# A change to a kernel

A Trainium2 kernel in raw Bass. Each change is traced through the code before it is run; then its result is given, and at the end why.

## The inputs

From the reference program:

~~~python
kernel_name = 'mk_decoder_postln_d2_seqx_r4_1a5188'
~~~

The reference program's inputs, by name, type and shape:

~~~text
x: float32 [8, 256, 256]
ctx_1024: float32 [8, 256, 256]
fside_BxSxS2_0: float32 [8, 256, 256]
mask_Bx1xSxS2_ik1: int32 [8, 1, 256, 256]
mask_Bx1xSxS2_bk0: bool [8, 1, 256, 256]
L0_attn_Wz: float32 [4, 256, 64]
L0_attn_bz: float32 [4, 64]
L0_attn_Wh: float32 [4, 256, 64]
L0_attn_bh: float32 [4, 64]
L0_attn_Wg: float32 [256, 256]
L0_attn_bg: float32 [256]
L0_xattn_Wq: float32 [256, 256]
L0_xattn_bq: float32 [256]
L0_xattn_Wk: float32 [256, 256]
L0_xattn_bk: float32 [256]
L0_xattn_Wv: float32 [256, 256]
L0_xattn_bv: float32 [256]
L0_xattn_Wo: float32 [256, 256]
L0_xattn_bo: float32 [256]
L0_ffn_weight: float32 [256, 256]
L0_ffn_gamma: float32 [256]
L0_ffn_beta: float32 [256]
L1_attn_Wq: float32 [256, 256]
L1_attn_bq: float32 [256]
L1_attn_Wk: float32 [256, 256]
L1_attn_bk: float32 [256]
L1_attn_Wv: float32 [256, 256]
L1_attn_bv: float32 [256]
L1_attn_Wo: float32 [256, 256]
L1_attn_bo: float32 [256]
L1_attn_rel_k: float32 [41, 16]
L1_attn_rel_v: float32 [41, 16]
L1_xattn_Wk: float32 [256, 256]
L1_xattn_bk: float32 [256]
L1_xattn_Wq: float32 [256, 256]
L1_xattn_bq: float32 [256]
L1_xattn_Wv: float32 [256, 256]
L1_xattn_bv: float32 [256]
L1_xattn_Wo: float32 [256, 256]
L1_xattn_bo: float32 [256]
L1_ffn_w_gate: int32 [768, 256]
L1_ffn_w_up: int32 [768, 256]
L1_ffn_w_down: int32 [256, 768]
~~~

## The kernel

This version passes the check below. Parts that the changes do not touch are left out, as marked.

~~~python
from contextlib import ExitStack
import concourse.bass as bass
import numpy as np
from concourse import mybir
F32 = mybir.dt.float32
BF16 = mybir.dt.bfloat16
I32 = mybir.dt.int32
U8 = mybir.dt.uint8
ALU = mybir.AluOpType
ACT = mybir.ActivationFunctionType
AX = mybir.AxisListType
RMAX = bass.bass_isa.ReduceOp.max
RADD = bass.bass_isa.ReduceOp.add
P = 128
B, S, D = 8, 256, 256
H, DH = 16, 16
HID = 768
FT = D // P
# ... lines 19 to 26 left out
VW = 32
NB = 2 * REL
RW = P + REL - 1
EW = P + RW
NPART = 15
NBAND = NPART + NB - 1
NSTEP = 14
PAD0 = NPART + REL - 1
BW = PAD0 + P + REL
COLS = ["bz0", "bz1", "bh0", "bh1", "bg0", "bg1", "x0_bq0", "x0_bq1", "x0_bk0", "x0_bk1",
        "sa_bq0", "sa_bq1", "sa_bk0", "sa_bk1", "x1_bq0", "x1_bq1", "x1_bk0", "x1_bk1",
        "rel_v_last",
        "x0_bv0", "x0_bv1", "sa_bv0", "sa_bv1", "x1_bv0", "x1_bv1"] + [f"head{i}" for i in range(8)] + ["half0", "half1"]
ROWS = ["x0_bo", "sa_bo", "x1_bo"]
WMATS = ["Wz", "Wh", "Wg", "x0_Wq", "x0_Wk", "x0_Wv", "x0_Wo", "ffn", "sa_Wq", "sa_Wk", "sa_Wv",
         "sa_Wo", "x1_Wq", "x1_Wk", "x1_Wv", "x1_Wo"]
def ge(eng, sem, value):
    if isinstance(value, int) and value <= 0:
        return
    eng.wait_ge(sem, value)
def hold(eng, sem, value):
    if isinstance(value, int) and value <= 0:
        return
    eng.wait_ge(sem, value)
    eng.nop(nofuse=True)
class Steps:
    def __init__(self, eng, sem, batch, per):
        self.eng, self.sem, self.start, self.per, self.n = eng, sem, batch * per, per, 0
    def __call__(self, ins):
        self.n += 1
        ins.then_inc(self.sem, 1)
    def wait(self):
        self.eng.wait_ge(self.sem, self.start + self.n)
    def hold(self):
        hold(self.eng, self.sem, self.start + self.n)
    def end(self):
        assert self.n == self.per, (self.n, self.per)
def decoder_kernel(nc, xT, ctxT, fside, mask0, mask1, wmats, cols_d, rows_d, gb, gate_up, down,
                   ident_d, rel_k_d, rel_v_d, mix_d, consts_d, out):
    ctx = ExitStack()
    with ctx:
        def sb(name, shape, dt=F32):
            return ctx.enter_context(nc.sbuf_tensor(name, shape, dt))
        def sem(name):
            return nc.alloc_semaphore(name)
        bank = [ctx.enter_context(nc.psum_tensor(f"bank{i}", [P, 512], F32)) for i in range(8)]
        x_feat = sb("x_feat", [P, FT, B * S])
        x_tok = sb("x_tok", [P, B, TT, D])
        c_feat = sb("c_feat", [P, FT, B * S])
        w_all_mats = sb("w_all_mats", [P, len(WMATS), FT, D])
        W = {n: w_all_mats[:, i, :, :] for i, n in enumerate(WMATS)}
        cols = sb("cols", [P, len(COLS)])
        rows = sb("rows", [1, len(ROWS) * D])
        ones = sb("ones", [1, P])
        ident = sb("ident", [P, P])
        neghalf = sb("neghalf", [P, TT])
        q_heads = sb("q_heads", [P, H // FT, FT, S])
        q_full = sb("q_full", [P, FT, S])
        q_par = sb("q_par", [P, 2, 2, FT, S])
        k_two = sb("k_two", [P, 2, FT, S])
        v_two = sb("v_two", [P, 2, TT, H, VW])
        Sx = sb("Sx", [P, 2, TT, S])
        Pr = sb("Pr", [P, 2, TT, S])
        mq = sb("mq", [P, 4, TT])
        mq_two = sb("mq_two", [P, 2, 4, TT])
        rl = sb("rl", [P, TT, H])
        at = sb("at", [P, TT, D])
        aT = sb("aT", [P, FT, S])
        bias_rep = sb("bias_rep", [P, D])
        y_sb = sb("y_sb", [P, TT, D])
        st = sb("st", [P, TT, 6])
        mv = sb("mv", [P, TT, 2])
        ve = sb("ve", [P, TT])
        rstd = sb("rstd", [P, TT])
        xn = sb("xn", [P, TT, D])
        def col(name):
            i = COLS.index(name)
            return cols[:, i:i + 1]
        def row(name):
            i = ROWS.index(name)
# ... lines 107 to 113 stand in the diff
        const_made = sem("const_made")
        skew = nc.dram_tensor("skew_scratch", (2, TT, H // 2, P, EW, 2), F32, kind="Internal").ap()
        values = nc.dram_tensor("context_values", (B, P, TT, H, VW), F32, kind="Internal").ap()
        band = nc.dram_tensor("band_scratch", (TT, H // 2, P, BW, 2), F32, kind="Internal").ap()
        affine = nc.dram_tensor("affine_rows", (B, P, TT, D), F32, kind="Internal").ap()
        def batch(t, b):
            return t[:, :, bass.ds(b * S, S)]
        def norm_begin(dve, sem_steps, b, y_ready, y_ready_at, y, with_residual, res_scale=None,
                       parts=(0, 1, 2)):
            step = Steps(dve, sem_steps, b, 4 if with_residual else 3)
            yv = y[:, :].rearrange("p (t f) -> p t f", t=TT)
            src = y_sb if with_residual else yv
            first = 1 if with_residual else 0
            if 0 in parts:
                ge(dve, y_ready, y_ready_at)
            if 0 not in parts:
                pass
            elif res_scale is not None:
                step(dve.scalar_tensor_tensor(out=y_sb[:, :, :], in0=yv, scalar=res_scale,
                                              in1=x_tok[:, b, :, :], op0=ALU.mult, op1=ALU.add))
            elif with_residual:
                step(dve.tensor_tensor(y_sb[:, :, :], yv, x_tok[:, b, :, :], ALU.add))
            if 1 in parts:
                step.n = first
                if with_residual:
                    step.wait()
                for t in range(TT):
                    last = dve.bn_stats(st[:, t, :], src[:, t, :])
                step(last)
            if 2 in parts:
                step.n = first + 1
                step.hold()
                for t in range(TT):
                    last = dve.bn_aggr(mv[:, t, :], st[:, t, :])
                step(last)
                step.wait()
                step(dve.tensor_scalar(ve[:, :], mv[:, :, 1], EPS, None, ALU.add))
                step.end()
        def norm_end(dve, rstd_ready, b, xn_ready, free_waits, y=y_sb):
            for s, v in free_waits:
                ge(dve, s, v)
            dve.wait_ge(rstd_ready, b + 1)
            for t in range(TT):
                last = dve.tensor_scalar(xn[:, t, :], y[:, t, :], mv[:, t, 0:1], rstd[:, t:t + 1],
                                         ALU.subtract, ALU.mult)
            last.then_inc(xn_ready, 1)
        def transpose_tiles(pe, dst, src, done):
            dv = dst[:, :].rearrange("p (f t) -> p f t", f=FT)
            for i in range(TT):
                for j in range(FT):
                    last = pe.transpose(dv[:, j, i * P:(i + 1) * P], src[:, i, j * P:(j + 1) * P],
                                        ident[:, :])
            last.then_inc(done, 1)
        def project_cols(pe, dst, w, rhs, done):
            for m in range(FT):
                for k in range(FT):
                    last = pe.matmul(dst[:, m * S:(m + 1) * S], w[:, k, m * P:(m + 1) * P],
                                     rhs[:, k, :], start=(k == 0), stop=(k == FT - 1))
            last.then_inc(done, 1)
        def project_rows(pe, dst, src, w, done):
            for t in range(TT):
                for k in range(FT):
                    last = pe.matmul(dst[:, t * D:(t + 1) * D], src[:, k, t * P:(t + 1) * P],
                                     w[:, k, :], start=(k == 0), stop=(k == FT - 1))
            last.then_inc(done, 1)
        def glu_weights():
            return (dist[:, 0, 0:6, :].rearrange("p h s -> p (h s)").rearrange("p (k n) -> p k n", k=FT),
                    dist[:, 0, 6:12, :].rearrange("p h s -> p (h s)").rearrange("p (k n) -> p k n", k=FT),
                    dist[:, 1, 0:6, :])
        dist = sb("dist", [P, TT, H, S])
        ones_w = sb("ones_w", [P, P])
        bnd = sb("bnd", [P, TT, H * NBAND])
        dist_pairs = dist[:, :, :, :].rearrange("p t h s -> p t (h s)")\
            .rearrange("p t (e s v) -> p t e s v", e=H // 2, v=2)
        rw = sb("rw", [P, TT, H // FT // 2, RW, 2])
        rel_all = sb("rel_all", [P, NREL])
        rel_blocks = sb("rel_blocks", [P, TT, H // FT * NB])
        mix_parts = rw[:, 0, :, :, :].rearrange("p e w v -> p (e w v)")[:, 0:4 * P].rearrange("p (i n) -> p i n", i=2)
        rel_parts = rw[0:2 * NBAND, 1, :, :, :].rearrange("p e w v -> p (e w v)")[:, 0:8 * P]\
            .rearrange("p (i n) -> p i n", i=2)
        mix = sb("mix", [P, 2 * P])
        rel_mix = xn[0:2 * NBAND, :, :].rearrange("p t f -> p (t f)")
        den = sb("den", [P, 2, TT, H])
        rl_wide = sb("rl_wide", [P, TT, D])
        consts = sb("consts", [P, S + 2 * TT * NPART + TT * NSTEP])
        ot_mask = consts[:, 0:S]
        part_mask = consts[:, S:S + 2 * TT * NPART].rearrange("p (t w) -> p t w", t=TT)
        steps = consts[:, S + 2 * TT * NPART:].rearrange("p (t w) -> p t w", t=TT)
        rel_in = sem("rel_in")
        glu_in = sem("glu_in")
        bias_area = sb("bias_area", [P, 4, TT, S])
        bias_f = bias_area[:, 0, :, :]
        bias_two = bias_area[:, 1:3, :, :]
        mask_i = bias_area[:, 3, :, :].bitcast(I32)
        mask_b = sb("mask_b", [P, TT, S], U8)
        qb = sb("qb", [P, FT])
        zeros_made = sem("zeros_made")
        skew_zeroed = sem("skew_zeroed")
        band_zeroed = sem("band_zeroed")
        gz_mm, gh_mm, gg_mm, gy_mm, gx_mm = (sem(f"gru_{n}_mm") for n in "zhgyx")
        g_tanh, g_za, g_gate, g_h, g_y = (sem(f"gru_{n}") for n in ("tanh", "za", "gate", "h", "yT"))
# ... lines 215 to 221 stand in the diff
        z_bank, h_bank, g_bank, xT_bank, y_bank = bank[0], bank[1], bank[2], bank[4], bank[6]
        y_rows = y_bank[:, :].rearrange("p (t f) -> p t f", t=TT)
        def z_product(pe, b):
            ge(pe, g_tanh, b)
            project_cols(pe, z_bank, W["Wz"], batch(x_feat, b), gz_mm)
        def h_product(pe, b):
            ge(pe, g_zsteps, 2 * b)
            project_cols(pe, h_bank, W["Wh"], batch(x_feat, b), gh_mm)
        def gate_product(pe, b):
            pe.wait_ge(g_h, b + 1)
            ge(pe, g_gate, b)
            project_cols(pe, g_bank, W["Wg"], hh, gg_mm)
        def turn_y(pe, t):
            pe.wait_ge(g_y, t + 1)
            ge(pe, g_xn, t)
            transpose_tiles(pe, y_bank, yT, gy_mm)
        def turn_xn(pe, t, to):
            pe.wait_ge(g_xn, t + 1)
            ge(pe, g_evac, t)
# ... lines 241 to 259 stand in the diff
            gate_product(pe, 1)
            z_product(pe, 3)
            turn_xn(pe, 0, xT_bank)
            h_product(pe, 3)
            turn_y(pe, 1)
            gate_product(pe, 2)
            with pe.Fori(3, B - 1) as b:
                z_product(pe, b + 1)
                turn_xn(pe, b - 2, xT_bank)
                h_product(pe, b + 1)
                turn_y(pe, b - 1)
                gate_product(pe, b)
        def z_tanh(act, b):
            act.wait_ge(gz_mm, b + 1)
            ge(act, g_zsteps, 2 * (b - 1) + 1)
            ge(act, g_za, b)
            for m in range(FT):
                last = act.activation(th[:, m, :], z_bank[:, m * S:(m + 1) * S],
                                      ACT.Tanh, bias=hbias[:, m:m + 1], scale=0.5)
            last.then_inc(g_tanh, 1)
        def keep_part(act, b):
            act.wait_ge(g_tanh, b + 1)
            ge(act, g_h, b)
            act.activation(za, th[:, :, :], ACT.Identity, bias=hbias[:, 4:5], scale=-0.5).then_inc(g_za, 1)
        def gate_tanh(act, b):
            act.wait_ge(gg_mm, b + 1)
            ge(act, g_y, b)
            for m in range(FT):
                last = act.activation(tg[:, m, :], g_bank[:, m * S:(m + 1) * S],
                                      ACT.Tanh, bias=hbias[:, 2 + m:3 + m], scale=0.5)
            last.then_inc(g_gate, 1)
        def copy_xn(act, t, src):
            hold(act, gx_mm, t + 1)
            act.activation(batch(x_feat, t), src[:, :].rearrange("p (f t) -> p f t", f=FT), ACT.Copy)\
                .then_inc(g_evac, 1)
        def gru_gates(act):
            act.dma_start(W["Wz"][:, :, :], wmats[0].rearrange("(k p) n -> p k n", p=P)).then_inc(loaded_wz, 16)
            act.dma_start(cols[:, :], cols_d).then_inc(loaded_small, 16)
            act.dma_start(rows[:, :], rows_d).then_inc(loaded_small, 16)
            act.dma_start(ident[:, :], ident_d).then_inc(loaded_small, 16)
            act.wait_ge(g_half, 1)
            z_tanh(act, 0)
            keep_part(act, 0)
            z_tanh(act, 1)
            keep_part(act, 1)
            gate_tanh(act, 0)
            z_tanh(act, 2)
            keep_part(act, 2)
            gate_tanh(act, 1)
            with act.Fori(2, B - 1) as b:
                z_tanh(act, b + 1)
                copy_xn(act, b - 2, xT_bank)
                keep_part(act, b + 1)
                gate_tanh(act, b)
        def gated_input(dve, b):
            step = Steps(dve, g_zsteps, b, 2)
            dve.wait_ge(g_tanh, b + 1)
            step(dve.tensor_scalar(zz[:, :, :], th[:, :, :], 0.5, 0.5, ALU.mult, ALU.add))
            step.wait()
            dve.wait_ge(gh_mm, b + 1)
            for m in range(FT):
                last = dve.scalar_tensor_tensor(
                    out=hb[:, m, :], in0=h_bank[:, m * S:(m + 1) * S],
                    scalar=cols[:, 2 + m:3 + m], in1=zz[:, m, :], op0=ALU.add, op1=ALU.mult)
            step(last)
            step.end()
        def gated_output(dve, t):
            step = Steps(dve, g_steps, t, 1)
            dve.wait_ge(g_gate, t + 1)
            ge(dve, gy_mm, t)
            step(dve.scalar_tensor_tensor(out=yT, in0=tg, scalar=1.0, in1=hh, op0=ALU.add, op1=ALU.mult))
            step.wait()
            dve.scalar_tensor_tensor(out=yT, in0=yT, scalar=0.5, in1=batch(x_feat, t),
                                     op0=ALU.mult, op1=ALU.add).then_inc(g_y, 1)
            step.end()
        def scan(dve, b):
            dve.wait_ge(g_zsteps, 2 * b + 2)
            dve.wait_ge(g_za, b + 1)
            ge(dve, gg_mm, b)
            for m in range(FT):
                last = dve.tensor_tensor_scan(hh[:, m, :], za[:, m, :], hb[:, m, :], 0.0, ALU.mult, ALU.add)
            last.then_inc(g_h, 1)
        def gru_norm_begin(dve, t):
            norm_begin(dve, g_stat, t, gy_mm, t + 1, y_bank, False)
        def gru_norm_end(dve, t):
            norm_end(dve, g_rstd, t, g_xn, [(gx_mm, t), (g_kept, t)], y_rows)
        x0_prep, x0_bv_wide = sem("x0_prep"), sem("x0_bv_wide")
        def x0_constants(dve):
            qc = cols[:, COLS.index("x0_bq0"):COLS.index("x0_bq0") + 2]
            dve.tensor_scalar(qb[:, 0:2], qc, INV_SCALE, None, ALU.mult).then_inc(x0_prep, 1)
            for m in range(FT):
                wide = dve.tensor_scalar(aT[:, m, 0:P], ones_w[:, 0:P], col(f"x0_bv{m}"),
                                         None, ALU.mult)
            wide.then_inc(x0_bv_wide, 1)
            dve.memset(v_two[:, :, :, :, DH + 1:VW], 0.0)
            dve.memset(v_two[:, :, :, :, DH:DH + 1], 1.0)
        def gru_scans(dve):
            dve.memset(ones_w[:, :], 1.0).then_inc(const_made, 1)
            dve.memset(ones[:, :], 1.0).then_inc(const_made, 1)
            dve.memset(neghalf[:, :], -0.5).then_inc(const_made, 1)
            dve.memset(hbias[:, 4:5], 0.5)
            dve.wait_ge(loaded_small, 48)
            dve.tensor_scalar(hbias[:, 0:2], cols[:, 0:2], 0.5, None, ALU.mult)
# ... lines 363 to 380 stand in the diff
                gated_output(dve, b - 1)
                scan(dve, b)
                gru_norm_begin(dve, b - 1)
        def gru_inverse(pool, t):
            pool.wait_ge(g_stat, 3 * (t + 1))
            pool.tensor_tensor(rstd[:, :], ve[:, :], neghalf[:, :], ALU.pow).then_inc(g_rstd, 1)
        def gru_keep(pool, t):
            hold(pool, g_xn, t + 1)
            pool.tensor_copy(x_tok[:, t, :, :], xn[:, :, :]).then_inc(g_kept, 1)
        def gru_inverses(pool):
            pool.memset(dist[:, 1, :, :], 0.0).then_inc(zeros_made, 1)
            pool.wait_ge(const_made, 3)
            with pool.Fori(0, B - 3) as b:
                gru_inverse(pool, b)
                gru_keep(pool, b)
# ... lines 396 to 404 stand in the diff
                sp.dma_start(c_feat[:, k, :], ctxT[k * P:(k + 1) * P, :]).then_inc(loaded_c, 16)
            sp.dma_start(rel_all[:, :], rel_k_d).then_inc(rel_in, 16)
            sp.dma_start(rel_parts, rel_v_d.rearrange("i p n -> p i n")).then_inc(rel_in, 16)
            sp.dma_start(mix_parts, mix_d.rearrange("i p n -> p i n")).then_inc(rel_in, 16)
            sp.dma_start(consts[:, :], consts_d).then_inc(rel_in, 16)
        norm_gb = bnd[:, 0, 0:2 * D].rearrange("p (i d) -> p i d", i=2)
        wneg, absw, wmask = q_full[:, :, :], Pr[:, 0, :, 0:S], Pr[:, 1, :, 0:S]
        W_ffn = W["ffn"]
        wst = sb("w_stats", [P, 3])
        sc = sb("ffn_scalars", [P, 6])
        amax = sb("amax", [P, B])
        pmax = sb("pmax", [P, 2])
        f_st = sb("ffn_st", [P, TT, 6])
        f_mv = sb("ffn_mv", [P, TT, 2])
        f_ve = sb("ffn_ve", [P, TT])
        f_rstd_sb = sb("ffn_rstd", [P, TT])
        neg_magic = sb("neg_magic", [P, 1])
        tern = sb("tern", [P, FT, D], BF16)
        ident_bf = sb("ident_bf", [P, P], BF16)
        x_aff = dist[:, 0, :, :].rearrange("p h s -> p (h s)").rearrange("p (b t f) -> p b t f", b=B, t=TT)
        f_stat, f_rstd, f_steps, f_normed, f_peaks, f_last = (
            sem(f"fold_{n}") for n in ("stat", "rstd", "steps", "normed", "peaks", "last"))
        gb_in, w_sum, w_mm, w_steps, a_steps, part_max, row_max, max_mm = (
            sem(f"ffn_{n}") for n in ("gb_in", "w_sum", "w_mm", "w_steps", "a_steps", "part_max", "row_max", "max_mm"))
        KV_EARLY = 9
        FF_EARLY = 3
        v_stage = dist[:, 1, :, :].rearrange("p h s -> p (h s)").rearrange("p (s h v) -> p s h v", s=4 * TT, v=VW)
        kv_mm, kv_sb, stage_made = sem("context_mm"), sem("context_sb"), sem("stage_made")
        v_stored = [sem(f"values_stored{i}") for i in range(4)]
        affine_stored = sem("affine_stored")
        q_tok = sb("q_tok", [P, TT, D], BF16)
        q_feat = sb("q_feat", [P, FT, S], BF16)
        def context_bank(i):
            return bank[i % 4 if i < KV_EARLY else 4 + i % 2]
        def project_context(pe, i):
            ge(pe, kv_sb, i - 3 if i < KV_EARLY else i - 1)
            if i < B:
                project_rows(pe, context_bank(i), batch(c_feat, i), W["x1_Wv"], kv_mm)
            else:
                project_cols(pe, context_bank(i), W["x1_Wk"], batch(c_feat, i - B), kv_mm)
        def keep_context(act, i):
            act.wait_ge(kv_mm, i + 1)
            if i < B:
                if i == 0:
                    act.wait_ge(stage_made, 1)
                ge(act, v_stored[i % 4], 16 * (i // 4))
                last = act.activation(v_stage[:, TT * (i % 4):TT * (i % 4 + 1), :, 0:DH],
                                      context_bank(i)[:, :].rearrange("p (t h d) -> p t h d", t=TT, h=H), ACT.Copy)
            else:
                for m in range(FT):
                    last = act.activation(batch(c_feat, i - B)[:, m, :], context_bank(i)[:, m * S:(m + 1) * S],
                                          ACT.Identity, bias=col(f"x1_bk{m}"), scale=1.0)
            last.then_inc(kv_sb, 1)
        def store_values(sp, b):
            sp.wait_ge(kv_sb, b + 1)
            sp.dma_start(values[b], v_stage[:, TT * (b % 4):TT * (b % 4 + 1), :, :]).then_inc(v_stored[b % 4], 16)
        x1_q_mm, x1_q_sb, x1_q_split, x1_bv_wide, x1_bias_mm, x1_bias_sb, x1_prep, x1_mask_in, x1_bias_made = (
            sem(f"x1_{n}") for n in ("q_mm", "q_sb", "q_split", "bv_wide", "bias_mm", "bias_sb", "prep", "mask_in",
                                     "bias_made"))
        x1_v_in = [sem(f"x1_v_in{i}") for i in range(2)]
        x1_bias_two = bias_area[:, 1:3, :, :]
        def x1_project_q(pe, b, to):
            project_cols(pe, to, W["x1_Wq"], batch(x_feat, b), x1_q_mm)
        def x1_copy_q(act, b, src):
            act.wait_ge(x1_q_mm, b + 1)
            ge(act, x1_q_split, FT * b)
            for m in range(FT):
                last = act.activation(q_full[:, m, :], src[:, m * S:(m + 1) * S],
                                      ACT.Identity, bias=qb[:, m:m + 1], scale=INV_SCALE)
            last.then_inc(x1_q_sb, 1)
        def x1_split_half(pool, b, e):
            pool.tensor_scalar(q_par[:, b % 2, e, :, :], q_full[:, :, :], col(f"half{e}"), None,
                               ALU.mult).then_inc(x1_q_split, 1)
        def x1_mask_bias(pool, b):
            pool.wait_ge(x1_mask_in, 16 * (b + 1))
            pool.tensor_scalar(x1_bias_two[:, b % 2, :, :], mask_b[:, :, :], 0.0,
                               -1e10 * INV_SCALE, ALU.is_equal, ALU.mult).then_inc(x1_bias_made, 1)
        def x1_load_values(sp, b):
            sp.dma_start(v_two[:, b % 2, :, :, :], values[b]).then_inc(x1_v_in[b % 2], 16)
        def x1_load_mask(sp, b):
            ge(sp, x1_bias_made, b)
            sp.dma_start(mask_b[:, :, :], mask1[b].rearrange("(t p) k -> p t k", p=P)).then_inc(x1_mask_in, 16)
        def attention_bias():
            name = "x0"
            wq, wk, wv, wo = (W[f"{name}_W{c}"] for c in "qkvo")
# ... lines 490 to 513 left out
            with nc.Block(no_gpsimd_drain=True) as block:
                @block.tensor
                def _(pe):
# ... lines 517 to 555 left out
                    def project_q(b):
                        project_cols(pe, m_bank, wq, batch(x_feat, b), q_mm)
# ... lines 558 to 755 left out
                def _(dve):
# ... lines 757 to 897 left out
                    gated_input(dve, B - 1)
# ... lines 899 to 1079 left out
        def attention_mask():
            name = "x1"
            wo = W[f"{name}_Wo"]
# ... lines 1083 to 1140 left out
            with nc.Block(no_gpsimd_drain=True) as block:
# ... lines 1142 to 1323 left out
                def _(act):
# ... lines 1325 to 1341 left out
                    def turn_x(b):
                        act.wait_ge(xt_mm, b + 1)
                        act.activation(batch(x_feat, b), m_bank[:, :].rearrange("p (f t) -> p f t", f=FT),
# ... lines 1345 to 1531 left out
                def _(pool):
# ... lines 1533 to 1559 left out
                    def split_x(b, i):
                        whole = batch(x_feat, b)
# ... lines 1562 to 1627 left out
        def attention_relative():
            wq, wk, wv, wo = (W[f"sa_W{c}"] for c in "qkvo")
# ... lines 1630 to 1686 left out
            with nc.Block(no_gpsimd_drain=True) as block:
                @block.tensor
                def _(pe):
# ... lines 1690 to 1741 left out
                    def project_q(b):
                        pe.wait_ge(x2_sb, b + 1)
                        project_cols(pe, q_bank(b), wq, batch(x_feat, b), q_mm)
                    def project_k(b):
                        project_cols(pe, m_bank, wk, batch(x_feat, b), k_mm)
                    def project_v(b):
                        project_rows(pe, m_bank, batch(x_feat, b), wv, v_mm)
# ... lines 1749 to 1991 left out
                    for m in range(FT):
                        pe.matmul(s_bank[2][:, 0:D], x1_wide[:, m, :], W["x1_Wo"][:, m, :], start=(m == 0), stop=False)
# ... lines 1994 to 2000 left out
                def _(act):
# ... lines 2002 to 2042 left out
                    def turn_x(b):
                        act.wait_ge(xt_mm, b + 1)
                        src = m_bank if b < B - 2 else s_bank[3]
                        act.activation(batch(x_feat, b), src[:, :].rearrange("p (f t) -> p f t", f=FT),
# ... lines 2047 to 2056 left out
                    def copy_normed(f):
                        act.wait_ge(xt2_mm, f + 1)
                        act.activation(batch(x_feat, f), xt2_bank(f)[:, :].rearrange("p (f t) -> p f t", f=FT),
# ... lines 2060 to 2504 left out
_INS = ["xT", "ctxT", "fside", "mask0", "mask1", "wmats", "cols", "rows", "gb", "gate_up", "down",
        "ident", "rel_k", "rel_v", "mix", "consts"]
def lay_out(x, ctx_1024, fside_BxSxS2_0, mask_Bx1xSxS2_ik1, mask_Bx1xSxS2_bk0, w):
# ... lines 2508 to 2512 left out
    mats = {"Wz": w["L0_attn_Wz"].transpose(bn).reshape(D, D), "Wh": w["L0_attn_Wh"].transpose(bn).reshape(D, D),
            "Wg": w["L0_attn_Wg"], "ffn": mat(w["L0_ffn_weight"])}
# ... lines 2515 to 2555 left out
    return {
        "xT": mat(np.asarray(x).reshape(B * S, D)), "ctxT": mat(np.asarray(ctx_1024).reshape(B * S, D)),
        "fside": np.asarray(fside_BxSxS2_0), "mask0": np.asarray(mask_Bx1xSxS2_ik1).reshape(B, S, S),
        "mask1": np.asarray(mask_Bx1xSxS2_bk0).reshape(B, S, S),
        "wmats": np.stack([mats[n] for n in WMATS]),
# ... lines 2561 to 2582 left out
~~~

## The check

Each version is built for the chip and then run in the instruction-level simulator with its race detector on. The run must end, and the outputs must be finite and agree with the reference within bounds. A version can fail by a data race, a semaphore race, a deadlock, NaN or inf, wrong values, a read of memory that it has not written, or a refusal by the build. The simulator fills memory that was never written with NaN and refuses most reads of bytes that still belong to an earlier tile. The race detector takes semaphore waits and drains, with what follows from them, as order. Queue order serves between TensorE's matmuls and transposes, except in the row-tile case below; on another engine it does not order a compute instruction's write after an earlier compute instruction's read, whatever the distance. It also counts as data races, when nothing orders them, two engines on one PSUM bank and 32-partition quadrant, reads included; two matmuls from different row tiles of one tiling mode into one bank and quadrant; and two Pool instructions in which different Q7 cores both read or both write the same 16 partitions, the cores being counted from each operand's start partition. A wait on an engine's compute instruction covers its earlier compute instructions. Most reads of SBUF or PSUM bytes last written under another tensor's name are refused, padding included.

## Change 1, to the kernel above

~~~diff
--- before.py
+++ after.py
@@ -107,7 +107,6 @@
             return rows[:, i * D:(i + 1) * D]
         loaded_x0 = sem("loaded_x_first")
         loaded_x = sem("loaded_x_rest")
-        loaded_gru = sem("loaded_gru_weights")
         loaded_c = sem("loaded_c")
         loaded_w = sem("loaded_w")
         loaded_small = sem("loaded_small")
@@ -215,7 +214,7 @@
         g_steps, g_stat, g_rstd, g_xn = (sem(f"gru_{n}") for n in ("steps", "stat", "rstd", "xn"))
         g_half, g_evac, g_kept = sem("gru_half"), sem("gru_evac"), sem("gru_kept")
         g_zsteps = sem("gru_zsteps")
-        loaded_wz, loaded_wh, loaded_wg = (sem(f"loaded_{n}") for n in ("Wz", "Wh", "Wg"))
+        loaded_wz, loaded_wh, loaded_wg, loaded_x1 = (sem(f"loaded_{n}") for n in ("Wz", "Wh", "Wg", "x_second"))
         hbias = sb("hbias", [P, 5])
         th, za, zz = q_full, k_two[:, 0, :, :], k_two[:, 1, :, :]
         hb, hh, tg, yT = Sx[:, 0, :, :], Sx[:, 1, :, :], Pr[:, 0, :, 0:S], Pr[:, 1, :, 0:S]
@@ -241,19 +240,20 @@
             transpose_tiles(pe, to, xn, gx_mm)
         def gru_products(pe):
             pe.wait_ge(const_made, 3)
-            for i in range(10):
+            for i in range(8):
                 pe.matmul(bank[7][:, 0:P], ones_w[:, :], ones_w[:, :], start=True, stop=True)
             pe.wait_ge(loaded_x0, 16)
             pe.wait_ge(loaded_wz, 16)
             z_product(pe, 0)
             pe.wait_ge(loaded_wh, 16)
             h_product(pe, 0)
-            pe.wait_ge(loaded_x, 16 * FT)
+            pe.wait_ge(loaded_x1, 16)
             z_product(pe, 1)
             h_product(pe, 1)
             pe.wait_ge(loaded_wg, 16)
             gate_product(pe, 0)
             pe.wait_ge(loaded_small, 48)
+            pe.wait_ge(loaded_x, 16 * FT)
             z_product(pe, 2)
             h_product(pe, 2)
             turn_y(pe, 0)
@@ -363,18 +363,18 @@
             dve.tensor_scalar(hbias[:, 2:4], cols[:, 4:6], 0.5, None, ALU.mult).then_inc(g_half, 1)
             gated_input(dve, 0)
             scan(dve, 0)
-            x0_constants(dve)
+            gated_input(dve, 1)
             dve.wait_ge(loaded_x0, 16)
-            dve.wait_ge(loaded_x, 16 * FT)
-            gated_input(dve, 1)
             gated_output(dve, 0)
             scan(dve, 1)
             gru_norm_begin(dve, 0)
             gated_input(dve, 2)
             gru_norm_end(dve, 0)
+            dve.wait_ge(loaded_x1, 16)
             gated_output(dve, 1)
             scan(dve, 2)
             gru_norm_begin(dve, 1)
+            dve.wait_ge(loaded_x, 16 * FT)
             with dve.Fori(3, B - 1) as b:
                 gated_input(dve, b)
                 gru_norm_end(dve, b - 2)
@@ -396,9 +396,11 @@
         def first_loads(sp):
             sp.dma_start(x_feat[:, :, 0:S], xT[:, 0:S].rearrange("(k p) n -> p k n", p=P)).then_inc(loaded_x0, 16)
             sp.dma_start(W["Wh"][:, :, :], wmats[1].rearrange("(k p) n -> p k n", p=P)).then_inc(loaded_wh, 16)
+            sp.dma_start(x_feat[:, :, S:2 * S], xT[:, S:2 * S].rearrange("(k p) n -> p k n", p=P))\
+                .then_inc(loaded_x1, 16)
+            sp.dma_start(W["Wg"][:, :, :], wmats[2].rearrange("(k p) n -> p k n", p=P)).then_inc(loaded_wg, 16)
             for k in range(FT):
-                sp.dma_start(x_feat[:, k, S:], xT[k * P:(k + 1) * P, S:]).then_inc(loaded_x, 16)
-            sp.dma_start(W["Wg"][:, :, :], wmats[2].rearrange("(k p) n -> p k n", p=P)).then_inc(loaded_wg, 16)
+                sp.dma_start(x_feat[:, k, 2 * S:], xT[k * P:(k + 1) * P, 2 * S:]).then_inc(loaded_x, 16)
             for i, n in enumerate(WMATS[3:]):
                 sp.dma_start(W[n][:, :, :], wmats[i + 3].rearrange("(k p) n -> p k n", p=P)).then_inc(loaded_w, 16)
             for k in range(FT):
~~~

### Trace

1. Hunks in order.
   - Hunk 1 drops semaphore `loaded_gru`.
   - Hunk 2 adds semaphore `loaded_x1`.
   - Hunk 3 (PE) cuts 10 warm-up matmuls on bank 7 to 8, waits `loaded_x1` 16 before `z_product(1)`, and moves the `loaded_x` 32 wait before `z_product(2)`.
   - Hunk 4 (DVE) deletes the call `x0_constants(dve)`, puts `gated_input(dve, 1)` in its place, splits the x waits, and touches `qb`, `aT`, `v_two`, `zz`, `hb`.
   - Hunk 5 (SP) splits the x_feat load into batch 0, batch 1 and batches 2 to 7, with Wg before the last.

2. Semaphore names: no printed line increments or waits `loaded_gru`, and the four-name tuple matches four strings. One goes and one comes, so the count is unchanged. A use in the left-out lines cannot be excluded, but none is printed.

3. Loads: with S=256, batch 0 is columns 0:256, batch 1 is 256:512, and the loop loads 512:2048 for k=0,1. The union is the whole of x_feat and the pieces do not overlap. `loaded_x1` gets 16 from one DMA. `loaded_x` gets 16 from each of two, and both waits ask for 32, so no partial sum of two DMAs can meet them. The Trainium skill's DMA page says only the full increment shows that the data has landed; every wait here is for the full amount.

4. PE: does a product read x before it lands? `z_product(0)` follows `loaded_x0`; `z_product(1)` and `h_product(1)` follow `loaded_x1`; `gate_product(0)` reads hh and Wg after `loaded_wg`; `z_product(2)` follows `loaded_x` 32. Later trips, 3 in the middle and 7 last, come after it in the same stream. The eight warm-ups write bank 7 with `start=True`, and fewer of them alters no count, since none increments. Closed.

5. DVE reads of x: `gated_output(0)` reads batch 0 after `loaded_x0` 16. `gated_output(1)` reads batch 1 after `dve.wait_ge(loaded_x1, 16)`. In the Fori, b=3 reads batch 2 and b=6 reads batch 5, after `loaded_x` 32. Closed.

6. Does `gated_input(1)`, now straight after `scan(0)`, overwrite `zz` or `hb` too early? The last `zz` read is the second product of `gated_input(0)`, which raises g_zsteps to 2; `scan` waits `g_zsteps` 2 on DVE before `zz` is rewritten. `hb` is read by `scan(0)`. `gh_mm` 2 does not follow from `g_h`, but `step.wait()` waits for g_zsteps 3, the increment of an instruction issued after the scan, and that wait covers the scan. Closed.

7. Can the early pipeline stall? `z_tanh(1)` needs gz_mm 2, g_zsteps 1 and g_za 1. `h_product(1)` needs g_zsteps 2, which `gated_input(0)` gives. `gated_input(1)` then has g_tanh 2 and gh_mm 2. `gate_product(0)` needs g_h 1 from `scan(0)`. `gated_output(0)` gets g_gate 1. No cycle here, and the DMA order on SP holds no wait.

8. What went with `x0_constants(dve)`? Its body writes `qb[:, 0:2]` with `.then_inc(x0_prep, 1)`, then `aT[:, m, 0:P]` with `wide.then_inc(x0_bv_wide, 1)`, then sets `v_two[..., DH+1:VW]` to 0 and `v_two[..., DH:DH+1]` to 1. The `+` lines hold no new call. The definition stays, but no printed line calls it now. Hence x0_prep and x0_bv_wide stay at 0 in everything printed.

9. Are these products consumed? The definition serves `attention_bias`, whose name is "x0"; its PE, ACT and DVE bodies are mostly left out, so the exact waits are not visible. The two semaphores are declared beside this one producer and exist only to be waited on. The printed `x1_copy_q` shows how qb serves as a per-head query bias, and the x0 counterpart needs the scaled x0_bq. A wait for x0_prep or x0_bv_wide at 1 would never be met. Without such a wait, the qb, aT and v_two padding bytes would be read unwritten.

10. Weighing: the loads, waits and the moved `gated_input(1)` hold. The deleted call is the certain loss, on every schedule, of the only printed increments of x0_prep and x0_bv_wide. A consumer waits before it reads, so the engine that needs qb or the widened bias should stop for ever in the x0 attention, before any unwritten byte is read. The unseen waits leave a smaller chance of an uninitialised read instead. The forecast is a deadlock.

Verdict before the run: it deadlocks (chance of passing: 5 in 100).

### Result

The version deadlocked.

~~~text
DeadlockException: Deadlock detected!
simulate(): machine quiescent with 22 timeline(s) still parked — deadlock:
  The program has branches, so an instruction said to be still to come may never run.
  Core 0: PE is stuck at I-224 (Matmult, kernel.py:646): x0_bv_wide (Sem134) is 0 and must be >= 1. Nothing found on this core adds to it.
  Core 0: ACT is stuck at I-2136 (EventSemaphore, just before kernel.py:710): x0_prep (Sem133) is 0 and must be >= 1. Nothing found on this core adds to it.
  Core 0: PL is stuck at I-4275 (TensorScalarPtr, kernel.py:989): x0_q_sb (Sem177) is 0 and 
~~~

## Trying a fix

Steps 8 to 10 found this. PE at I-224 needs x0_bv_wide (Sem134) at 1 and ACT at I-2136 needs x0_prep (Sem133) at 1; both stay 0. Pool's wait for x0_q_sb (Sem177) likely follows from ACT's stop. The call to x0_constants must return.

~~~diff
--- before.py
+++ after.py
@@ -365,4 +365,5 @@
             scan(dve, 0)
             gated_input(dve, 1)
+            x0_constants(dve)
             dve.wait_ge(loaded_x0, 16)
             gated_output(dve, 0)
~~~

Both semaphores get their one increment again, and qb, aT and the v_two padding are written. After gated_input(dve, 1), the earlier waits for loaded_small and g_zsteps still cover cols and ones_w. None of these three tensors aliases a printed GRU buffer, and the helper waits for nothing, so no cycle arises. The split loads keep full-count waits. What remains is a fault in the later, mostly unseen attention code that the deadlock hid. Chance of passing: 93 in 100.

The patched version passed the check.

The run confirms that the restored call ends the deadlock and that no second fault was hidden behind it; the patched version was not run on a chip. The patch cures the fault and keeps the split loads and the earlier `gated_input(dve, 1)`. It adds no wait, but the helper's instructions stand ahead of `gated_output(dve, 0)` again. Directly after `scan(dve, 0)` would be another place. That Pool's wait follows from ACT's stop remains a guess at left-out lines.

## Why change 1 failed

The rule that decides the case comes from the code and the message: a wait for a count that the semaphore has not yet reached can pass only if some instruction that still runs adds to that semaphore. Before the change, the call after `scan(dve, 0)` supplied both increments and filled the buffers. A chip would hang too: the Trainium skill's page on hangs lists an unsatisfiable set of semaphore waits as a cause. Not run on a chip.

The trace in hindsight. The forecast was right. One detail is false: step 9 calls `qb` a per-head bias, but `bias=qb[:, m:m + 1]` gives every partition, and so every feature of half `m`, its own value; the forecast does not rest on it. Step 8 decided it. Step 9 rested on left-out lines, since the consuming waits are not printed, and inferred them from the semaphores' declaration and the use of `qb`; the message confirms both. The alternative in step 10, an uninitialised read, is settled against as the first failure. The patched version has the same new loads and keeps `gated_input(dve, 1)` straight after `scan(dve, 0)`, so it bears out steps 3 to 7 in the simulator.

To carry over. When a reordering removes a call to a setup helper, list the semaphores its body increments and the buffers it fills, and find for each another line that still does so.
